# A change to a kernel

A Trainium2 kernel in raw Bass. Each change is traced through the code before it is run; then its result is given, and at the end why.

## The inputs

From the reference program:

~~~python
kernel_name = 'mk_gnn_preln_d1_gnn_r8_a41c92'
~~~

The reference program's inputs, by name, type and shape:

~~~text
x: float32 [12500, 64]
src: int32 [200000]
dst: int32 [200000]
edge_type_64: int32 [200000]
edge_weight1: float32 [200000, 1]
L0_gnn_basis: float32 [64, 64, 64]
L0_gnn_comp: float32 [64, 64]
L0_gnn_bias: float32 [64]
L0_gnn_res_w: float32 [64, 64]
L0_gnn_res_b: float32 [64]
L0_gnn_gamma: float32 [64]
L0_gnn_beta: float32 [64]
~~~

## The kernel

This version passes the check below. Parts that the changes do not touch are left out, as marked.

~~~python
import math
from contextlib import ExitStack
import concourse.bass as bass
from concourse import mybir
F32 = mybir.dt.float32
I32 = mybir.dt.int32
U8 = mybir.dt.uint8
BF16 = mybir.dt.bfloat16
ALU = mybir.AluOpType
ACT = mybir.ActivationFunctionType
AX = mybir.AxisListType.X
P = 128
BANK = 512
LN_EPS = 1e-5
BN_EPS = 1e-5
GT = 8
GE = GT * P
CLS = 8
NZB = 4
NRB = NZB + 3
ZT = 2
NZS = 8
NY = 36
NOH = 20
NFP = 5
UT = 4
UG = 4
ADD_LATE = 6
TILES_AHEAD, HEADS_AHEAD, HQ = 10, 6, 4
LNT = 14
HEAD, MAIN = 528, 512
HC = 4
FIRST_PARTS = ((0, 1), (1, 3), (3, 8))
FIRST = FIRST_PARTS[-1][1]
HB = 8
NRING = 8
HEAD_ENDS = (215, 304, 373, 431, 482, HEAD)
HEAD_NODES = (5, 6, 7, 8, 9, 9)
SUM_NODES = 256
HALF = 32
NABS = 16
NHOH = 11
NHP = 5
HLAG = 3
REL_STEP = 1
FLUSH_LATE = 8
WIN_BLOCK = 13
WINS = (36, 42, 48, 52, 56, 62, 66, 72, 78, 82)
WIN = max(WINS)
DONE, DONE_STEP = ((176, 9), (187, 11), (194, 12)), 5
FINAL = (12, 0, 1, 2, 3, 4, 5, 6, 7, 8, 9, 10, 11)
POOL_SCALES = (1, 4, 7, 11)
ACT_TAKES = (9, 10)
REGS = 32
ACT_TILES, ACT_EVERY, ACT_LATE = 2, 80, 15
SP_EVERY, SP_FIRST, NSP = 80, 80, 3
X_STEP = 16
DVE_FROM = 24
def rgcn_kernel(nc, x, src, dst, etype, weight, basis, comp, bias, res_w, res_b, gamma, beta, out):
    N, F = x.shape
    E = src.shape[0]
    R = comp.shape[0]
    NT = math.ceil(N / P)
    LAST = N - (NT - 1) * P
    NQ = NT // 2
    NCH = math.ceil(NT * P / BANK)
    NCLS = R // CLS
    NG = math.ceil(E / GE)
    LE = E - (NG - 1) * GE
    NTILES = math.ceil(E / P)
    HG = HEAD // GT
    NGZ = NG - HG
    GA, GB = math.ceil(NGZ / 2), NGZ // 2
    EH = HEAD * P
    HR, EX = MAIN // HC, HEAD - MAIN
    NHB = HEAD // HB
    NHK = len(HEAD_ENDS)
    NZT = NTILES - HEAD
    NLN = NT // LNT
# ... lines 80 to 82 left out
    NU = GT // UT
    units = [range(u * UT, min((u + 1) * UT, NZT)) for u in range(math.ceil(NZT / UT))]
    seq = [(HEAD + t, u, k, len(tiles)) for u, tiles in enumerate(units) for k, t in enumerate(tiles)]
    assert len(seq) == NZT
    unit_end = [n for n, (_, _, k, size) in enumerate(seq) if k == size - 1]
    def window(u):
        return WINS[u // (WIN_BLOCK * NU)]
    IDX_FROM = (FIRST, 64)
    chunk_of = [sum(t >= end for end in HEAD_ENDS) for t in range(HEAD)]
    chunk_from = (0,) + HEAD_ENDS[:-1]
    METAS = ["key", "weight", "half", ("idx", 0), ("rel", 0), ("wgt", 0), ("idx", 1), ("rel", 1), ("wgt", 1), "hstats", "zstats"]
    METAS_AT = 4
    STATS_AT = METAS_AT + len(METAS) + 1
    assert METAS[-1] == "zstats" and STATS_AT + NHK < NCH
    HKEYS_AT, ZROWS_AT = 2, 3
    EPI = 2 * BANK
    NEPI = math.ceil(NT * P / EPI)
# ... lines 100 to 102 left out
    EPI_EARLY = done_from[-1]
    LONE = len(units) // UG * UG
    group_end = [unit_end[u // UG * UG + UG - 1] for u in range(LONE)] + unit_end[LONE:]
# ... lines 106 to 112 left out
    TAIL_ROWS = (N - (NEPI - 1) * EPI) // epi_run[-1]
    assert N % 2 == 0 and (N - (NEPI - 1) * EPI) % epi_run[-1] == 0 and epi_run[-1] == 2 and BANK % epi_run[0] == 0
    DUMP = NT * P
    ROWS = DUMP + P
# ... lines 117 to 129 left out
    HEAD_FROM, HEAD_UNTIL = 4, unit_end[done_unit[0]] - 2 * NOH
# ... lines 131 to 152 left out
    sp_tiles, act_tiles = ([t for t in sorted(owner) if owner[t][0] == q] for q in ("sp", "act"))
    pool_tiles = [t for t in range(NZT) if t not in owner]
    pool_nth = {t: q for q, t in enumerate(pool_tiles)}
    ROW = 4 * F
    table = nc.dram_tensor("z_table", [NCLS * N * CLS, F], F32)
    table_bytes = table[:, :].rearrange("(a n) f -> a (n f)", a=1).bitcast(U8)
    accd = nc.dram_tensor("acc_rows", [ROWS, F], F32)
    hd = nc.dram_tensor("head_rows", [NHB, P, HB * F], F32)
    wd = nc.dram_tensor("w_full", [P, HALF * F], F32)
    with ExitStack() as ctx:
        def sb(name, shape, dt=F32):
            return ctx.enter_context(nc.sbuf_tensor(name, shape, dt))
        def sem(name):
            return ctx.enter_context(nc.semaphore(name))
        ARENA = NT * P + SUM_NODES + 16
        NCLEAR, NSC = math.ceil(ARENA / 2048), SUM_NODES * HALF // 2048
# ... lines 169 to 181 left out
        def rest(size):
            free[0] += size
            assert free[0] <= NCH * BANK
            return rflat[:, free[0] - size:free[0]]
# ... lines 186 to 188 left out
        ab = rest(NABS * 2 * F).rearrange("p (s a f) -> p s a f", s=NABS, f=F)
# ... lines 190 to 193 left out
        HOH = max(HEAD_NODES) * HALF
        hoh = fetched[:, (NSP + ACT_TILES) * F:(NSP + ACT_TILES) * F + NHOH * HOH].rearrange("p (s n) -> p s n", s=NHOH)
# ... lines 196 to 203 left out
        oh = shared[:, NY * F:NY * F + NOH * WIN].rearrange("p (s n) -> p s n", n=WIN)
# ... lines 205 to 215 left out
        rel_all = sb("rel_all", [P, NG * GT])
        wgt_all = sb("wgt_all", [P, NG * GT])
# ... lines 218 to 238 left out
        iota = sb("iota", [P, max(HEAD_NODES) * HALF])
# ... lines 240 to 262 left out
        zps = ctx.enter_context(nc.psum_tensor("zps", [P, NZB, BANK], F32))
        aps = ctx.enter_context(nc.psum_tensor("aps", [P, 2, BANK], F32))
        mps = ctx.enter_context(nc.psum_tensor("mps", [P, 2, BANK], F32))
# ... lines 266 to 289 left out
        s_oh, s_agg, s_acc = sem("s_oh"), sem("s_agg"), sem("s_acc")
        s_hld = [sem(f"s_hld{k}") for k in range(2)]
        s_hc, s_hsq, s_hvar, s_hdev, s_hw, s_hab = (
            sem(n) for n in ("s_hc", "s_hsq", "s_hvar", "s_hdev", "s_hw", "s_hab"))
        s_hoh, s_hagg, s_hadd, s_rel, s_flush, s_hout = (
            sem(n) for n in ("s_hoh", "s_hagg", "s_hadd", "s_rel", "s_flush", "s_hout"))
# ... lines 296 to 302 left out
        CT = BANK // P
        def tiles_of(c):
            return range(c * CT, min((c + 1) * CT, NT))
        def meta_parts(n):
            return 3 if METAS[n] == "hstats" else 2
# ... lines 308 to 318 left out
        def dve_takes(job):
            return job[0] == "z" and job[2] >= DVE_FROM and job[2] % (BANK // P) > 0 and job[1] % 2 == 1
# ... lines 321 to 346 left out
        def bank_of(job):
            return ring_banks[at[job] % NRB]
        def bank_free(e, job):
            n = at[job]
            if n >= NRB:
                e.wait_ge(*nth[jobs[n - NRB]])
            elif n in (NZB, NZB + 1):
                e.wait_ge(s_hidx, len(IDX_FROM))
        NST = NCLS // ZT
        STORES = [(t, h) for t in range(NT) for h in range(NST)]
        zview = table[:, :].rearrange("(n r) f -> n (r f)", r=R)
        def head_due(n):
            return max(0, min(NHB, int((62 + 3.05 * n / 2 - 34) / (1.28 * HB))))
        def store_filled(e, n):
            t, h = STORES[n]
            for i in range(ZT - 2, ZT):
                e.wait_ge(*nth["z", h * ZT + i, t])
        def table_landed(e):
            for k in range(NZS):
                e.wait_ge(s_zst[k], 16 * len(range(k, len(STORES), NZS)))
        def head_stored(e):
            for k in range(NRING):
                e.wait_ge(s_hst[k], 16 * len(range(k, NHB, NRING)))
        def fast_path_flag(e):
            e.wait_ge(s_flag, 1)
            return e.value_load(flag_i[0:1, 0:1], min_val=0, max_val=1)
        places = {}
        def fetch(e, t, r, to, landed):
            ch, g = divmod(seq[t][1] // NU, GA)
            if r % REGS == 0:
                places[t] = [e.alloc_register(f"place{t}_{r + k}") for k in range(REGS)]
                e.load(places[t], last_rows[g:g + 1, ch, r:r + REGS])
            at_byte = e.snap(places[t][r % REGS], donate=True, min_val=0, max_val=(NCLS * N * CLS - 1) * ROW)
            e.dma_start(to[r:r + 1, :].bitcast(U8), table_bytes[:, bass.ds(at_byte, ROW)]).then_inc(landed, 16)
        def head_psum(t):
            return (mps[:, 0, :], mps[:, 1, :], zps[:, 0, :], aps[:, 1, :], zps[:, 2, :])[t % NHP]
        def unit_psum(u):
            if u >= LONE:
                return (aps[:, 0, :], zps[:, 2, :], zps[:, 1, :])[u - LONE]
            return (aps[:, 0, u % UG * WIN:(u % UG + 1) * WIN], zps[:, 1, u % UG * WIN:(u % UG + 1) * WIN])[u // UG % 2]
        def halves_psum(n):
            return (zps[:, 0, :], zps[:, NZB - 1, :], mps[:, 0, :], mps[:, 1, :])[n % NZB]
# ... lines 389 to 391 left out
        def final_psum(n):
            if n in ACT_TAKES:
                return (aps[:, 1, :], mps[:, 1, :])[ACT_TAKES.index(n)]
            return (zps[:, 0, :], zps[:, 1, :], zps[:, 2, :], zps[:, 3, :], aps[:, 0, :])[dve_adds.index(n) % NFP]
        def out_rows(rows, n):
            n0, n1, run = n * EPI, min((n + 1) * EPI, N), epi_run[n]
            return rows[n0:n1, :].rearrange("(i j) f -> i (j f)", j=run), xoflat[0:(n1 - n0) // run, n0 // P * F:(n0 // P + run) * F]
        def load_x(e, n):
            rows, to = out_rows(x, n)
            e.dma_start(to, rows).then_inc(s_xre, 16)
        block = ctx.enter_context(nc.Block())
        @block.sync
        def _(e):
# ... lines 405 to 419 left out
            def store_head(b):
                e.wait_ge(s_hg[b % NRING], 16 * HB * (b // NRING + 1))
                e.dma_start(hd[b, :, :], ring[:, b % NRING, :, :].rearrange("p i f -> p (i f)")).then_inc(s_hst[b % NRING], 16)
            stored = 0
            for n, (t, h) in enumerate(STORES):
# ... lines 425 to 432 left out
                e.dma_start(zview[t * P:t * P + rows, h * ZT * BANK:(h + 1) * ZT * BANK],
                            zst[0:rows, n % NZS, :, :].rearrange("p k n -> p (k n)")).then_inc(s_zst[n % NZS], 16)
            for b in range(stored, NHB):
                store_head(b)
            flag = fast_path_flag(e)
            with e.If(flag < 1):
# ... lines 439 to 441 left out
                for arr, to in ((src, idx_all), (dst, rel_all[:, :].bitcast(I32)), (etype, acc_i), (weight, wgt_all)):
                    e.dma_start(to[:, 0:whole], arr[0:whole * P].rearrange("(t p) -> p t", p=P),
                                allow_slow_non_contiguous=True).then_inc(s_g["ld"], 16)
                    e.dma_start(to[0:E - whole * P, whole:whole + 1], arr[whole * P:E].rearrange("(p t) -> p t", t=1)).then_inc(s_g["ld"], 16)
                    if arr is not weight:
# ... lines 447 to 452 left out
                for a, b in zip(cuts, cuts[1:]):
                    e.dma_start(av[:, a:b], zflat[:, 0:b - a]).then_inc(s_g["clr"], 16)
                e.wait_ge(s_g["add"], 16 * NTILES)
                e.wait_ge(s_g["clr"], 16 * (len(cuts) - 1))
                e.dma_start(xo, accd[0:NT * P, :].rearrange("(t p) f -> p t f", p=P)).then_inc(s_g["back"], 16)
# ... lines 458 to 460 left out
            with e.Else():
# ... lines 462 to 465 left out
                for b in range(2):
                    e.dma_start(hs[:, b, :, :].rearrange("p i f -> p (i f)"), hd[b, :, :]).then_inc(s_hld[b], 16)
                table_landed(e)
                e.wait_ge(s_met, 3)
                for j, t in enumerate(sp_tiles):
                    if j >= NSP:
                        e.wait_ge(s_agg, sp_tiles[j - NSP] + 1)
                    for r in range(P):
                        fetch(e, t, r, sp_rows[:, j % NSP, :], s_sp[j % NSP])
            for k, n in enumerate(dve_adds):
                rows, frm = out_rows(out, n)
                e.wait_ge(s_oc, k + 1)
                e.dma_start(rows, frm).then_inc(s_out, 16)
            e.wait_ge(s_out, 16 * NEPI)
        @block.gpsimd
        def _(e):
# ... lines 482 to 495 left out
            e.iota(iota[:, :], [[1, max(HEAD_NODES) * HALF]], base=0, channel_multiplier=0,
                   allow_small_or_imprecise_dtypes=True).then_inc(s_cst, 1)
            e.iota(dumprow[:, :], [[1, 1]], base=DUMP, channel_multiplier=1,
                   allow_small_or_imprecise_dtypes=True).then_inc(s_cst, 1)
            for t in range(HEAD):
                for k, (a, _) in enumerate(FIRST_PARTS):
# ... lines 502 to 514 left out
            with e.If(flag < 1):
                e.wait_ge(s_g["me"], 1)
                e.wait_ge(s_g["clr"], 16 * math.ceil(ROWS // P * F / 2048))
                with e.Fori(0, NTILES) as t:
# ... lines 519 to 521 left out
                    e.indirect_dma_start(out=gy[:, :], out_offset=None, in_=table[:, :],
                                         in_offset=bass.IndirectOffsetOnAxis(ap=gidx[:, :], axis=0)).then_inc(s_g["y"], 16)
                    e.wait_ge(s_g["sum"], t + 1)
                    e.sem_inc(s_g["go"], 1)
                    e.indirect_dma_start(out=accd[:, :], out_offset=bass.IndirectOffsetOnAxis(ap=gsidx[:, :], axis=0),
                                         in_=gsum[:, :], in_offset=None, compute_op=ALU.add).then_inc(s_g["add"], 16)
                    e.wait_ge(s_g["add"], t * 16 + 16)
            with e.Else():
                e.wait_ge(s_me, len(METAS))
                for q, t in enumerate(pool_tiles):
                    col = seq[t][0]
                    if q >= NY:
                        e.wait_ge(s_agg, pool_tiles[q - NY] + 1)
                    e.indirect_dma_start(out=ys[:, q % NY, :], out_offset=None, in_=table[:, :],
                                         in_offset=bass.IndirectOffsetOnAxis(ap=idx_all[:, col:col + 1], axis=0)
                                         ).then_inc(s_y[q % NY], 16)
            e.wait_ge(s_st, 7)
            for n in pool_scales:
                y = acc[:, n * EPI:n * EPI + epi_width[n]]
                e.tensor_scalar(y, y, bmv[:, 6:7], bmv[:, 8:9], ALU.mult, ALU.add).then_inc(s_scp, 1)
        @block.scalar
        def _(e):
            def head_rows(arr):
                return arr[0:MAIN * P].rearrange("(p n) -> p n", p=HR)
            def extra_rows(arr):
                return arr[MAIN * P:EH].rearrange("(p n) -> p n", p=EX)
            for k, (a, b) in enumerate(FIRST_PARTS):
                e.dma_start(idx_first[:, a:b], src[a * P:b * P].rearrange("(t p) -> p t", p=P),
                            allow_slow_non_contiguous=True).then_inc(s_first[k], 16)
            e.dma_start(hsrc_i[0:HR, :], head_rows(src)).then_inc(s_hsrc, 16)
            e.dma_start(xsrc_i[:, :], extra_rows(src)).then_inc(s_hsrc, 16)
# ... lines 553 to 564 left out
            def take(job, to, frm):
                e.wait_ge(s_pz, at[job] + 1)
                e.activation(to, frm, ACT.Copy).then_inc(s_ez, 1)
            def square(c):
                e.wait_ge(s_xc, c + 1)
                if c >= 2:
                    e.wait_ge(s_var, c - 1)
                e.activation(sq[:, c % 2, :, :], xr[:, c * LNT:(c + 1) * LNT, :], ACT.Square).then_inc(s_sq, 1)
            def deviation(c):
                e.wait_ge(s_var, c + 1)
                e.activation(mom[:, 2, c * LNT:(c + 1) * LNT], mom[:, 1, c * LNT:(c + 1) * LNT], ACT.Sqrt).then_inc(s_dev, 1)
# ... lines 576 to 592 left out
            def second_part(c):
                n = X0 + c
                w = min(BANK, NT * P - c * BANK)
                e.wait_ge(s_rem, n + 1)
                e.activation(xp[F:P, c, 0, 0:w], rem[F:P, n % 2, 0:w], ACT.Copy).then_inc(s_p2, 1)
# ... lines 598 to 635 left out
            with e.If(flag >= 1):
                def clear(to, func=ACT.Copy, **bias):
                    w = to.shape[1]
                    return e.activation(to, ones[:, 0:1].broadcast_to([P, w]), func, scale=0.0, **bias)
# ... lines 640 to 642 left out
                for a in range(0, ARENA, 2048):
                    clear(acc[:, a:min(a + 2048, ARENA)], ACT.Identity, bias=bias_low[:, :]).then_inc(s_acc, 1)
                table_landed(e)
                for a in range(0, SUM_NODES * HALF, 2048):
                    clear(sacc[:, a:a + 2048]).then_inc(s_flush, 1)
                for kind, n, *_ in sums:
# ... lines 649 to 656 left out
                        e.activation(hm[:, n % 2, 2, :], hm[:, n % 2, 1, :], ACT.Sqrt).then_inc(s_hdev, 1)
                    elif kind == "factor":
                        e.wait_ge(s_hw, n + 1)
                        for i in range(HB):
                            t = n * HB + i
                            if t >= NABS:
                                e.wait_ge(s_hagg, t - NABS + 1)
                            for a in range(2):
                                last = e.activation(ab[:, t % NABS, a, :], hs[:, n % 2, i, :], ACT.Relu,
                                                    scale=hw[:, n % 2, 0, i, a:a + 1], bias=hw[:, n % 2, 1, i, a:a + 1])
                            last.then_inc(s_hab, 1)
                        if n + 2 < NHB:
                            e.wait_ge(s_hab, HB * (n + 1))
                            e.dma_start(hs[:, n % 2, :, :].rearrange("p i f -> p (i f)"), hd[n + 2, :, :]).then_inc(s_hld[n % 2], 16)
                    elif kind == "clear" and n + 1 < NHK:
                        for q in range(NSC):
                            e.wait_ge(s_rel, NSC * n + q + 1)
                            part = sacc.rearrange("p (n r) -> p n r", r=HALF)[:, :, q * HALF // NSC:(q + 1) * HALF // NSC]
                            e.activation(part, ones[:, 0:1].unsqueeze(2).broadcast_to([P, SUM_NODES, HALF // NSC]),
# ... lines 676 to 692 left out
            for k, n in enumerate(ACT_TAKES):
# ... lines 694 to 696 left out
                e.wait_ge(s_oca, k + 1)
                e.dma_start(rows, frm).then_inc(s_out, 16)
        @block.vector
        def _(e):
            steps = {s_dv: 0, s_tail: 0, s_g["fix"]: 0}
            def link(ins, s=s_dv):
                steps[s] += 1
                ins.then_inc(s, 1)
                e.wait_ge(s, steps[s])
# ... lines 706 to 709 left out
            e.tensor_copy(xhalf_f[0:EX, :], xsrc_i[:, :]).then_inc(s_hcast, 1)
            def take_main(to_all, r0, r1, b=mps[:, 0, :]):
                return e.tensor_copy(to_all[:, r0 * HC:r1 * HC].rearrange("p (g i) -> p i g", i=HC),
                                     b[:, 0:HC * P].rearrange("p (i g) -> p i g", i=HC)[:, :, r0:r1])
            e.wait_ge(s_hrow, 1)
            take_main(idx_all, 0, IDX_FROM[1] // HC).then_inc(s_hidx, 1)
            take_main(idx_all, IDX_FROM[1] // HC, HR)
            e.tensor_copy(idx_all[:, MAIN:HEAD], mflat[:, HC * P:HC * P + EX]).then_inc(s_hidx, 1)
            def centre(c):
                t0, t1 = c * LNT, (c + 1) * LNT
                e.wait_ge(s_x[c], 32 if c == NLN - 1 else 16)
                link(e.tensor_reduce(mom[:, 0, t0:t1], xr[:, t0:t1, :], AX, ALU.add))
                link(e.tensor_scalar(xmean[:, t0:t1], mom[:, 0, t0:t1], 1.0 / F, None, ALU.mult))
                e.tensor_tensor(xr[:, t0:t1, :], xr[:, t0:t1, :],
                                xmean[:, t0:t1].unsqueeze(2).broadcast_to([P, LNT, F]), ALU.subtract).then_inc(s_xc, 1)
            def variance(c):
                t0, t1 = c * LNT, (c + 1) * LNT
                e.wait_ge(s_sq, c + 1)
                link(e.tensor_reduce(mom[:, 1, t0:t1], sq[:, c % 2, :, :], AX, ALU.add))
                e.tensor_scalar(mom[:, 1, t0:t1], mom[:, 1, t0:t1], 1.0 / F, LN_EPS, ALU.mult, ALU.add).then_inc(s_var, 1)
            def scale(c):
                t0, t1 = c * LNT, (c + 1) * LNT
                e.wait_ge(s_dev, c + 1)
                e.reciprocal(xfac[:, t0:t1], mom[:, 2, t0:t1]).then_inc(s_ln, 1)
            def duplicate(c):
                t0, t1 = c * BANK // P, min((c + 1) * BANK // P, NT)
                e.wait_ge(s_ln, math.ceil(t1 / LNT))
                if c >= 2:
                    e.wait_ge(s_pz, at["x", c - 2] + 1)
                e.tensor_tensor(xdup[:, c % 2, 0:t1 - t0, :, :],
                                xr[:, t0:t1, :].unsqueeze(2).broadcast_to([P, t1 - t0, 2, F]),
                                xfac[:, t0:t1].unsqueeze(2).unsqueeze(3).broadcast_to([P, t1 - t0, 2, F]),
                                ALU.mult).then_inc(s_dup, 1)
# ... lines 743 to 772 left out
            def stats_of_head(b):
                for k, to in ((0, base_h), (1, span_h)):
                    e.tensor_copy(to[:, 0:MAIN].rearrange("p (g i) -> p i g", i=HC),
                                  b[k][0:1, 0:HC * P].rearrange("p (i g) -> p i g", i=HC)[:, :, 0:HR])
                    last = e.tensor_copy(to[:, MAIN:HEAD], b[2][0:1, k * EX:(k + 1) * EX])
                last.then_inc(s_me, 1)
                link(e.engine_nop())
            def stats_of_chunk(k):
                a, b = chunk_from[k], HEAD_ENDS[k]
                e.tensor_reduce(over[:, k:k + 1], span_h[:, a:b], AX, ALU.max)
                link(e.tensor_reduce(chunk_f[:, k:k + 1], base_h[:, a:b], AX, ALU.min))
                link(e.tensor_scalar(base_h[:, a:b], base_h[:, a:b], chunk_f[:, k:k + 1], float(HALF), ALU.subtract, ALU.mult))
                link(e.tensor_reduce(over[:, NHK + k:NHK + k + 1], base_h[:, a:b], AX, ALU.max))
                e.tensor_scalar(over[:, k:k + 1], over[:, k:k + 1], float(HEAD_NODES[k] - 1), None, ALU.subtract)
                link(e.tensor_scalar(over[:, NHK + k:NHK + k + 1], over[:, NHK + k:NHK + k + 1],
                                     float((SUM_NODES - HEAD_NODES[k]) * HALF), None, ALU.subtract))
            spans = over[:, 2 * NHK:2 * NHK + NU * len(WINS)].rearrange("p (h k) -> p h k", h=NU)
            undone = over[:, 2 * NHK + NU * len(WINS):]
            def stats_of_groups(b):
                e.tensor_copy(base_i[:, :].rearrange("p (g h) -> p h g", h=NU),
                              b[0][0:1, 0:NU * NGZ].rearrange("p (h g) -> p h g", h=NU))
                e.tensor_reduce(spans, b[1][0:1, 0:NU * NGZ].rearrange("p (h k g) -> p h k g", h=NU, g=WIN_BLOCK),
                                AX, ALU.max).then_inc(s_me, 1)
# ... lines 796 to 809 left out
            def keys_of(rows, tiles, dst_of, ety_of, mod_of, key, half, low, high):
                def by_tile(a):
                    return a[0:rows, :].rearrange("p (c n) -> p c n", c=tiles)
                e.tensor_reduce(low, by_tile(dst_of), AX, ALU.min)
                link(e.tensor_reduce(high, by_tile(dst_of), AX, ALU.max))
                link(e.tensor_tensor(high, high, low, ALU.subtract))
                e.tensor_scalar(mod_of[0:rows, :], ety_of[0:rows, :], HALF - 1, None, ALU.bitwise_and)
                link(e.tensor_tensor(by_tile(key), by_tile(dst_of), low.unsqueeze(2).broadcast_to([rows, tiles, P]), ALU.subtract))
                e.tensor_scalar(half[0:rows, :], ety_of[0:rows, :], float(HALF), None, ALU.is_ge)
                return e.scalar_tensor_tensor(out=key[0:rows, :], in0=key[0:rows, :], scalar=float(HALF), in1=mod_of[0:rows, :],
                                              op0=ALU.mult, op1=ALU.add)
            def keys_of_head():
                e.wait_ge(s_hin, 16 * 6)
                keys_of(EX, 1, xdst_i, xety_i, xmod_i, xkey_f, xhalf_f, xspan[:, 0:1], xspan[:, 1:2])
                keys_of(HR, HC, hdst_i, hety_i, hmod_i, hkey_f, hhalf_f,
                        hspan[0:HR, 0, :], hspan[0:HR, 1, :]).then_inc(s_met, 1)
            def rows_of_table(ch, g):
                def parts(a):
                    return a[0:g, ch, :].rearrange("p (h n) -> p h n", h=NU)
                low, high, span = (gstat[0:g, ch, k, :] for k in range(3))
                e.wait_ge(s_zin, 16 * 18)
                e.tensor_reduce(low, parts(dst_i), AX, ALU.min)
                link(e.tensor_reduce(high, parts(dst_i), AX, ALU.max))
                e.tensor_tensor(parts(rel_f), parts(dst_i), low.unsqueeze(2).broadcast_to([g, NU, UT * P]), ALU.subtract)
                e.tensor_tensor(span, high, low, ALU.subtract)
                link(e.scalar_tensor_tensor(out=idx_f[0:g, ch, :], in0=src_i[0:g, ch, :], scalar=float(R),
                                            in1=ety_i[0:g, ch, :], op0=ALU.mult, op1=ALU.add))
                e.tensor_scalar(last_rows[0:g, ch, :], idx_f[0:g, ch, GE - P:GE], float(ROW), None, ALU.mult).then_inc(s_met, 1)
# ... lines 838 to 857 left out
            def products(c):
                for n in range(c * CT * NST, min((c + 1) * CT, NT) * NST):
                    t, h = STORES[n]
                    rows = LAST if t == NT - 1 else P
                    mine = [i for i in range(ZT) if dve_takes(("z", h * ZT + i, t))]
                    if mine:
                        e.wait_ge(s_zst[n % NZS], 16 * (n // NZS))
                    for i in mine:
                        job = ("z", h * ZT + i, t)
                        e.wait_ge(s_pz, at[job] + 1)
                        e.tensor_copy(zst[0:rows, n % NZS, i, :], bank_of(job)[0:rows, :]).then_inc(s_dz, 1)
# ... lines 869 to 896 left out
            def moments(n):
                w = epi_width[n]
                y = acc[:, n * EPI:n * EPI + w]
                e.wait_ge(s_e1, n + 1)
                e.scalar_tensor_tensor(out=y, in0=halves_psum(n)[:, 0:w], scalar=0.0, in1=res[:, n, 0:w],
                                       op0=ALU.max, op1=ALU.add).then_inc(s_ey, 1)
                e.wait_ge(s_ey, n + 1)
                e.bn_stats(bst[:, n, :], y if n < NEPI - 1 else y[:, 0:TAIL_ROWS]).then_inc(s_bst, 1)
# ... lines 905 to 914 left out
            with e.If(flag < 1):
# ... lines 916 to 924 left out
                with e.Fori(0, NTILES) as t:
                    e.tensor_copy(gdst[:, 0:1], rel_all[:, bass.ds(t, 1)])
                    e.tensor_copy(gdst[:, 1:2], wgt_all[:, bass.ds(t, 1)]).then_inc(s_g["mul"], 1)
                    e.wait_ge(s_g["mul"], t * 4 + 1)
                    e.tensor_scalar(gdstb[:, :], ones[:, :], gdst[:, 0:1], None, ALU.mult).then_inc(s_g["bcast"], 1)
                    e.wait_ge(s_g["row"], t + 1)
                    e.tensor_scalar(geq[:, :], mps[:, 0, 0:P], gdst[:, 0:1], None, ALU.is_equal).then_inc(s_g["mul"], 1)
                    e.tensor_tensor(gnum[:, 1:2], dumprow[:, :], gdst[:, 0:1], ALU.subtract)
                    e.wait_ge(s_g["mul"], t * 4 + 2)
                    e.scalar_tensor_tensor(out=gjunk[:, :], in0=geq[:, :], scalar=1.0, in1=lower[:, :],
                                           op0=ALU.mult, op1=ALU.mult, accum_out=gnum[:, 0:1]).then_inc(s_g["mul"], 1)
                    e.wait_ge(s_g["mul"], t * 4 + 3)
                    e.tensor_scalar(gnum[:, 2:3], gnum[:, 0:1], 0.0, None, ALU.is_gt).then_inc(s_g["mul"], 1)
# ... lines 938 to 941 left out
                    e.wait_ge(s_g["y"], t * 16 + 16)
                    e.tensor_scalar(gyn[:, :], gy[:, :], gdst[:, 1:2], None, ALU.mult).then_inc(s_g["tc"], 1)
                    e.wait_ge(s_g["mm"], t + 1)
                    e.tensor_copy(gsum[:, :], mps[:, 1, 0:F]).then_inc(s_g["sum"], 1)
                for q in range(NQ):
                    e.wait_ge(s_g["tp"], q + 1)
                    e.tensor_scalar(acc[0:F, 2 * q * P:(2 * q + 1) * P], aps[0:F, q % 2, 0:P], cols[0:F, 0:1], None, ALU.add)
                    e.tensor_scalar(acc[F:P, (2 * q + 1) * P:(2 * q + 2) * P], aps[F:P, q % 2, 0:P], cols[F:P, 0:1], None,
                                    ALU.add).then_inc(s_g["back"], 1)
                e.engine_nop().then_inc(s_sum, 1)
                for n in range(EPI_EARLY):
                    moments(n)
            with e.Else():
                regs = [[e.alloc_register(f"off{k}_{i}") for i in range(HB)] for k in range(2)]
                bases = [e.alloc_register(f"base{k}") for k in range(GT)]
                added, heads = [0], []
                def add_up(u):
                    added[0] += 1
                    if u % GT == 0:
                        e.load(bases[0:min(GT, NGZ * NU - u)], base_i[0:1, u:min(u + GT, NGZ * NU)])
                    base = e.snap(bases[u % GT], min_val=0, max_val=N - 1)
                    e.wait_ge(s_agg, group_end[u] + 1)
                    e.wait_ge(s_acc, u + NCLEAR)
                    win = acc[:, bass.ds(base, window(u))]
                    e.tensor_tensor(win, win, unit_psum(u)[:, 0:window(u)], ALU.add).then_inc(s_acc, 1)
                def add_head(t):
                    b, i = divmod(t, HB)
                    w = HEAD_NODES[chunk_of[t]] * HALF
                    off = e.snap(regs[b % 2][i], min_val=0, max_val=SUM_NODES * HALF - w)
                    e.wait_ge(s_hagg, t + 1)
                    e.wait_ge(s_hadd, t)
                    e.wait_ge(s_flush, NSC * (chunk_of[t] + 1))
                    win = sacc[:, bass.ds(off, w)]
                    e.tensor_tensor(win, win, head_psum(t)[:, 0:w], ALU.add).then_inc(s_hadd, 1)
                def one_hot(t):
                    col, u, _, _ = seq[t]
                    w = window(u)
                    if t >= NOH:
                        e.wait_ge(s_agg, t - NOH + 1)
                    e.tensor_scalar(oh[:, t % NOH, 0:w], iota[:, 0:w], rel_all[:, col:col + 1], wgt_all[:, col:col + 1],
                                    ALU.is_equal, ALU.mult).then_inc(s_oh, 1)
                def head_one_hot(t):
                    w = HEAD_NODES[chunk_of[t]] * HALF
                    if t >= NHOH:
                        e.wait_ge(s_hagg, t - NHOH + 1)
                    e.tensor_scalar(hoh[:, t % NHOH, 0:w], iota[:, 0:w], rel_all[:, t:t + 1], wgt_all[:, t:t + 1],
                                    ALU.is_equal, ALU.mult).then_inc(s_hoh, 1)
                e.wait_ge(s_ez, emptied[s_ez])
                for t in range(TILES_AHEAD):
                    one_hot(t)
                for t in range(HEADS_AHEAD):
                    head_one_hot(t)
                for kind, t, *_ in sums:
# ... lines 995 to 1002 left out
                    elif kind == "centre":
# ... lines 1004 to 1006 left out
                        link(e.tensor_reduce(hm[:, b % 2, 0, :], rows, AX, ALU.add), s_tail)
                        e.tensor_scalar(hm[:, b % 2, 0, :], hm[:, b % 2, 0, :], -1.0 / F, None, ALU.mult).then_inc(s_hc, 1)
                    elif kind == "spread":
                        e.load(regs[t % 2], off_i[0:1, t * HB:(t + 1) * HB])
                        e.wait_ge(s_hsq, t + 1)
                        e.tensor_scalar(hm[:, t % 2, 1, :], hm[:, t % 2, 1, :], 1.0 / F, LN_EPS, ALU.mult, ALU.add).then_inc(s_hvar, 1)
                    elif kind == "factor":
                        e.wait_ge(s_hdev, t + 1)
                        c = slice(t * HB, (t + 1) * HB)
                        link(e.reciprocal(hm[:, t % 2, 2, :], hm[:, t % 2, 2, :]), s_tail)
                        if t >= 2:
                            e.wait_ge(s_hab, HB * (t - 1))
                        link(e.tensor_tensor(hw[:, t % 2, 0, :, 1], half_all[:, c], hm[:, t % 2, 2, :], ALU.mult), s_tail)
                        link(e.tensor_tensor(hw[:, t % 2, 0, :, 0], hm[:, t % 2, 2, :], hw[:, t % 2, 0, :, 1], ALU.subtract), s_tail)
                        e.tensor_tensor(hw[:, t % 2, 1, :, :], hw[:, t % 2, 0, :, :],
                                        hm[:, t % 2, 0, :].unsqueeze(2).broadcast_to([P, HB, 2]), ALU.mult).then_inc(s_hw, 1)
                    elif kind == "head":
                        if t + HEADS_AHEAD < HEAD:
                            head_one_hot(t + HEADS_AHEAD)
                        heads.append(t)
                        while len(heads) > HLAG:
                            add_head(heads.pop(0))
                    elif kind == "drain" and heads:
                        add_head(heads.pop(0))
                    elif kind == "flush":
                        base = e.value_load(chunk_i[0:1, t:t + 1], min_val=0, max_val=N - 1)
                        e.wait_ge(s_rel, NSC * (t + 1))
                        e.wait_ge(s_acc, NCLEAR + added[0])
                        win = acc[0:F, bass.ds(base, SUM_NODES)]
                        e.tensor_tensor(win, win, zps[0:F, NZB - 1, 0:SUM_NODES], ALU.add).then_inc(s_hout, 1)
                        e.wait_ge(s_hout, t + 1)
                while added[0] < len(units):
# ... lines 1039 to 1047 left out
            e.scalar_tensor_tensor(out=bmv[:, 3:4], in0=bmv[:, 2:3], scalar=bmv[:, 2:3],
                                   in1=bmv[:, 1:2], op0=ALU.mult, op1=ALU.add).then_inc(s_st, 1)
            e.wait_ge(s_st, 4)
            e.reciprocal(bmv[:, 5:6], bmv[:, 4:5]).then_inc(s_st, 1)
            e.wait_ge(s_st, 5)
            e.tensor_tensor(bmv[:, 6:7], bmv[:, 5:6], cols[:, 2:3], ALU.mult).then_inc(s_st, 1)
            e.wait_ge(s_st, 6)
            e.scalar_tensor_tensor(out=bmv[:, 8:9], in0=bmv[:, 0:1], scalar=bmv[:, 6:7], in1=cols[:, 3:4],
                                   op0=ALU.mult, op1=ALU.subtract, reverse1=True).then_inc(s_st, 1)
            e.wait_ge(s_xre, 16 * NEPI)
            for n in dve_adds:
                t0, k = 8 * n, epi_width[n] // P * 2
                e.wait_ge(s_o, FINAL.index(n) + 1)
                e.tensor_tensor(xo[:, t0:t0 + k, :], xo[:, t0:t0 + k, :],
                                final_psum(n)[:, 0:k * F].rearrange("p (t f) -> p t f", f=F), ALU.add).then_inc(s_oc, 1)
        @block.tensor
        def _(e):
            def transpose(to, frm, k):
                return e.matmul(to, lhsT=frm, rhs=ident[0:k, 0:k], is_transpose=True, start=True, stop=True)
            def bank(job):
                bank_free(e, job)
                return bank_of(job)
            def head_tiles(frm, extra):
                for i in range(HC):
                    transpose(mflat[:, i * P:i * P + HR], frm[0:HR, i * P:(i + 1) * P], HR)
                return transpose(mflat[:, HC * P:HC * P + EX], extra[0:EX, :], EX)
# ... lines 1074 to 1089 left out
            def transposed_x(c):
                b = bank(("x", c))
                t0, t1 = c * BANK // P, min((c + 1) * BANK // P, NT)
                e.wait_ge(s_dup, c + 1)
                for t in range(t0, t1):
                    last = transpose(b[:, (t - t0) * P:(t - t0 + 1) * P],
                                     xdup[:, c % 2, t - t0, :, :].rearrange("p a f -> p (a f)"), P)
                last.then_inc(s_pz, 1)
            def three_parts(to, stationary, moving):
                for a, (px, pw) in enumerate(((0, 0), (0, 1), (1, 2))):
                    last = e.matmul(to, lhsT=stationary(px, pw), rhs=moving(px, pw), start=(a == 0), stop=(a == 2))
                return last
            def product(c, t):
                b = bank(("z", c, t))
                ch, n0 = divmod(t * P, BANK)
                if c == 0 and n0 == 0:
                    e.wait_ge(s_xo, ch + 1)
                    e.wait_ge(s_p2, X0 + ch + 1)
                three_parts(b, lambda px, pw: xp[:, ch, px, n0:n0 + P],
                            lambda px, pw: wp[:, pw, c * CLS:(c + 1) * CLS, :].rearrange("p r f -> p (r f)")).then_inc(s_pz, 1)
            def residual(c):
                b = bank(("r", c))
                run = epi_run[c]
                for ch in range(2 * c, min(2 * c + 2, NCH)):
                    nodes = min(BANK, NT * P - ch * BANK)
                    i0 = (ch - 2 * c) * BANK // run
                    for h in range(2):
                        last = three_parts(
                            b[h * F:(h + 1) * F, 0:epi_width[c]].rearrange("p (q i) -> p q i", i=P)[:, :, i0:i0 + nodes // run],
                            lambda px, pw: wp[:, pw, R, :],
                            lambda px, pw: xp[:, ch, px, 0:nodes].rearrange("p (i q a) -> p a q i", a=2, q=run // 2)[:, h])
                last.then_inc(s_pz, 1)
# ... lines 1122 to 1169 left out
            def sum_halves(n):
                if n == 0:
                    e.wait_ge(s_ez, emptied[s_ez])
                    e.wait_ge(s_me, len(METAS))
                if n >= NZB:
                    e.wait_ge(s_ey, n - NZB + 1)
                w = epi_width[n]
                both = acc[:, n * EPI:n * EPI + 2 * w].rearrange("p (i q a) -> p a q i", a=2, q=epi_run[n] // 2)
                for h in range(2):
                    last = e.matmul(halves_psum(n)[h * F:(h + 1) * F, 0:w], lhsT=stack2[:, :], rhs=both[:, h],
                                    start=True, stop=True)
                last.then_inc(s_e1, 1)
            flag = fast_path_flag(e)
            with e.If(flag < 1):
                e.wait_ge(s_g["me"], 1)
                e.wait_ge(s_ez, emptied[s_ez])
                with e.Fori(0, NTILES) as t:
                    e.wait_ge(s_g["bcast"], t + 1)
                    transpose(mps[:, 0, 0:P], gdstb[:, :], P).then_inc(s_g["row"], 1)
                    e.wait_ge(s_g["tc"], t + 1)
                    e.matmul(mps[:, 1, 0:F], lhsT=geq[:, :], rhs=gyn[:, :], start=True, stop=True).then_inc(s_g["mm"], 1)
                e.wait_ge(s_g["back"], 16)
                for q in range(NQ):
                    if q >= 2:
                        e.wait_ge(s_g["back"], 16 + q - 1)
                    transpose(aps[:, q % 2, 0:P], xo[:, 2 * q:2 * q + 2, :].rearrange("p t f -> p (t f)"), P).then_inc(s_g["tp"], 1)
                e.wait_ge(s_sum, 1)
                for n in range(EPI_EARLY):
                    sum_halves(n)
            with e.Else():
                by_relation = sacc.rearrange("p (n r) -> p r n", r=HALF)
                e.wait_ge(s_ez, emptied[s_ez])
                for kind, t, *r in sums:
                    if kind == "tile":
# ... lines 1204 to 1208 left out
                        if t in pool_nth:
                            q = pool_nth[t]
                            e.wait_ge(s_y[q % NY], 16 * (q // NY + 1))
                            rows = ys[:, q % NY, :]
                        elif owner[t][0] == "sp":
                            j = owner[t][1]
                            e.wait_ge(s_sp[j % NSP], 16 * P * (j // NSP + 1))
                            rows = sp_rows[:, j % NSP, :]
                        else:
                            j = owner[t][1]
                            e.wait_ge(s_act[j], 16 * P)
                            rows = act_rows[:, j, :]
                        if k == 0:
                            e.wait_ge(s_oh, unit_end[u] + 1)
                        h, w = (k % 2) * F, window(u)
                        e.matmul(unit_psum(u)[h:h + F, 0:w], lhsT=rows, rhs=oh[:, t % NOH, 0:w],
                                 start=(k < 2), stop=(k >= size - 2)).then_inc(s_agg, 1)
                        if t in epi_after:
                            n = epi_after.index(t)
                            if n in done_from:
                                e.wait_ge(s_acc, done_unit[done_from.index(n)] + 1 + NCLEAR)
                                e.wait_ge(s_hout, NHK)
                            sum_halves(n)
                    elif kind == "head":
                        w = HEAD_NODES[chunk_of[t]] * HALF
                        if t % HQ == 0:
                            e.wait_ge(s_hab, min(t + HQ, HEAD))
                            e.wait_ge(s_hoh, min(t + HQ, HEAD))
                        if t >= NHP:
                            e.wait_ge(s_hadd, t - NHP + 1)
                        e.matmul(head_psum(t)[:, 0:w], lhsT=ab[:, t % NABS, :, :].rearrange("p a f -> p (a f)"),
                                 rhs=hoh[:, t % NHOH, 0:w], start=True, stop=True).then_inc(s_hagg, 1)
                    elif kind == "relations":
                        if r[0] == 0:
                            e.wait_ge(s_wf, 16)
                            e.wait_ge(s_hadd, HEAD_ENDS[t])
                            if t:
                                e.wait_ge(s_hout, t)
# ... lines 1247 to 1255 left out
            def begin_with_x(n):
                return e.matmul(final_psum(n), lhsT=ident[:, :], rhs=out_rows(x, n)[1], start=True, stop=False)
            begin_with_x(ACT_TAKES[0])
            e.wait_ge(s_st, 1)
            e.matmul(mps[:, 0, 0:2], lhsT=wmean[:, :], rhs=halves[:, :], start=True, stop=True)
            e.matmul(mps[:, 0, 2:3], lhsT=wdiff[:, :], rhs=halves[:, 0:1], start=True, stop=True).then_inc(s_st, 1)
            begin_with_x(ACT_TAKES[1])
            for i, n in enumerate(FINAL):
# ... lines 1264 to 1276 left out
_INS = ["x", "src", "dst", "edge_type_64", "edge_weight1", "L0_gnn_basis", "L0_gnn_comp", "L0_gnn_bias",
        "L0_gnn_res_w", "L0_gnn_res_b", "L0_gnn_gamma", "L0_gnn_beta"]
def kernel(**inputs):
# ... lines 1280 to 1284 left out
    for name in _INS:
# ... lines 1286 to 1289 left out
        args.append(nc.dram_tensor(f"in_{name}", a.shape, mybir.dt.from_np(a.dtype), kind="ExternalInput").ap())
    shape = inputs["x"].shape
    args.append(nc.dram_tensor("out_x", shape, F32, kind="ExternalOutput").ap())
# ... lines 1293 to 1296 left out
~~~

## The check

Each version is built for the chip and then run in the instruction-level simulator with its race detector on. The run must end, and the outputs must be finite and agree with the reference within bounds. A version can fail by a data race, a semaphore race, a deadlock, NaN or inf, wrong values, a read of memory that it has not written, or a refusal by the build. The simulator fills memory that was never written with NaN and refuses most reads of bytes that still belong to an earlier tile.

## Change 1, to the kernel above

~~~diff
--- before.py
+++ after.py
@@ -40,8 +40,7 @@
 HALF = 32
 NABS = 16
 NHOH = 11
-NHP = 5
-HLAG = 3
+HLAG = 6
 REL_STEP = 1
 FLUSH_LATE = 8
 WIN_BLOCK = 13
@@ -90,6 +89,14 @@
     IDX_FROM = (FIRST, 64)
     chunk_of = [sum(t >= end for end in HEAD_ENDS) for t in range(HEAD)]
     chunk_from = (0,) + HEAD_ENDS[:-1]
+    unit_of = [u for _, u, _, _ in seq]
+    head_width = [nodes * HALF for nodes in HEAD_NODES]
+    head_slots = [10 if 2 * w <= BANK else 5 for w in head_width]
+    head_lag = [HLAG if slots == 10 else HLAG // 2 for slots in head_slots]
+    head_last = [t + 1 == HEAD_ENDS[chunk_of[t]] or (t - chunk_from[chunk_of[t]] + 1) % (head_slots[chunk_of[t]] // 5 * 2) == 0
+                 for t in range(HEAD)]
+    head_said = [sum(head_last[:t]) + 1 for t in range(HEAD)]
+    assert HEAD % HQ == 0 and HB % HQ == 0 and HEAD_ENDS[-1] == HEAD
     METAS = ["key", "weight", "half", ("idx", 0), ("rel", 0), ("wgt", 0), ("idx", 1), ("rel", 1), ("wgt", 1), "hstats", "zstats"]
     METAS_AT = 4
     STATS_AT = METAS_AT + len(METAS) + 1
@@ -379,7 +386,9 @@
             at_byte = e.snap(places[t][r % REGS], donate=True, min_val=0, max_val=(NCLS * N * CLS - 1) * ROW)
             e.dma_start(to[r:r + 1, :].bitcast(U8), table_bytes[:, bass.ds(at_byte, ROW)]).then_inc(landed, 16)
         def head_psum(t):
-            return (mps[:, 0, :], mps[:, 1, :], zps[:, 0, :], aps[:, 1, :], zps[:, 2, :])[t % NHP]
+            half, k = divmod((t - chunk_from[chunk_of[t]]) % head_slots[chunk_of[t]], 5)
+            b = (mps[:, 0, :], mps[:, 1, :], zps[:, 0, :], aps[:, 1, :], zps[:, 2, :])[k]
+            return b[:, half * (BANK // 2):half * (BANK // 2) + head_width[chunk_of[t]]]
         def unit_psum(u):
             if u >= LONE:
                 return (aps[:, 0, :], zps[:, 2, :], zps[:, 1, :])[u - LONE]
@@ -469,7 +478,7 @@
                 e.wait_ge(s_met, 3)
                 for j, t in enumerate(sp_tiles):
                     if j >= NSP:
-                        e.wait_ge(s_agg, sp_tiles[j - NSP] + 1)
+                        e.wait_ge(s_agg, unit_of[sp_tiles[j - NSP]] + 1)
                     for r in range(P):
                         fetch(e, t, r, sp_rows[:, j % NSP, :], s_sp[j % NSP])
             for k, n in enumerate(dve_adds):
@@ -530,8 +539,8 @@
                 e.wait_ge(s_me, len(METAS))
                 for q, t in enumerate(pool_tiles):
                     col = seq[t][0]
-                    if q >= NY:
-                        e.wait_ge(s_agg, pool_tiles[q - NY] + 1)
+                    if q >= NY and (q == NY or unit_of[pool_tiles[q - NY]] > unit_of[pool_tiles[q - NY - 1]]):
+                        e.wait_ge(s_agg, unit_of[pool_tiles[q - NY]] + 1)
                     e.indirect_dma_start(out=ys[:, q % NY, :], out_offset=None, in_=table[:, :],
                                          in_offset=bass.IndirectOffsetOnAxis(ap=idx_all[:, col:col + 1], axis=0)
                                          ).then_inc(s_y[q % NY], 16)
@@ -660,13 +669,14 @@
                         for i in range(HB):
                             t = n * HB + i
                             if t >= NABS:
-                                e.wait_ge(s_hagg, t - NABS + 1)
+                                e.wait_ge(s_hagg, head_said[t - NABS])
                             for a in range(2):
                                 last = e.activation(ab[:, t % NABS, a, :], hs[:, n % 2, i, :], ACT.Relu,
                                                     scale=hw[:, n % 2, 0, i, a:a + 1], bias=hw[:, n % 2, 1, i, a:a + 1])
-                            last.then_inc(s_hab, 1)
+                            if i % HQ == HQ - 1:
+                                last.then_inc(s_hab, 1)
                         if n + 2 < NHB:
-                            e.wait_ge(s_hab, HB * (n + 1))
+                            e.wait_ge(s_hab, HB // HQ * (n + 1))
                             e.dma_start(hs[:, n % 2, :, :].rearrange("p i f -> p (i f)"), hd[n + 2, :, :]).then_inc(s_hld[n % 2], 16)
                     elif kind == "clear" and n + 1 < NHK:
                         for q in range(NSC):
@@ -960,7 +970,7 @@
                     if u % GT == 0:
                         e.load(bases[0:min(GT, NGZ * NU - u)], base_i[0:1, u:min(u + GT, NGZ * NU)])
                     base = e.snap(bases[u % GT], min_val=0, max_val=N - 1)
-                    e.wait_ge(s_agg, group_end[u] + 1)
+                    e.wait_ge(s_agg, unit_of[group_end[u]] + 1)
                     e.wait_ge(s_acc, u + NCLEAR)
                     win = acc[:, bass.ds(base, window(u))]
                     e.tensor_tensor(win, win, unit_psum(u)[:, 0:window(u)], ALU.add).then_inc(s_acc, 1)
@@ -968,24 +978,28 @@
                     b, i = divmod(t, HB)
                     w = HEAD_NODES[chunk_of[t]] * HALF
                     off = e.snap(regs[b % 2][i], min_val=0, max_val=SUM_NODES * HALF - w)
-                    e.wait_ge(s_hagg, t + 1)
+                    e.wait_ge(s_hagg, head_said[t])
                     e.wait_ge(s_hadd, t)
                     e.wait_ge(s_flush, NSC * (chunk_of[t] + 1))
                     win = sacc[:, bass.ds(off, w)]
-                    e.tensor_tensor(win, win, head_psum(t)[:, 0:w], ALU.add).then_inc(s_hadd, 1)
+                    e.tensor_tensor(win, win, head_psum(t), ALU.add).then_inc(s_hadd, 1)
                 def one_hot(t):
-                    col, u, _, _ = seq[t]
+                    col, u, k, size = seq[t]
                     w = window(u)
                     if t >= NOH:
-                        e.wait_ge(s_agg, t - NOH + 1)
-                    e.tensor_scalar(oh[:, t % NOH, 0:w], iota[:, 0:w], rel_all[:, col:col + 1], wgt_all[:, col:col + 1],
-                                    ALU.is_equal, ALU.mult).then_inc(s_oh, 1)
+                        e.wait_ge(s_agg, unit_of[t - NOH] + 1)
+                    made = e.tensor_scalar(oh[:, t % NOH, 0:w], iota[:, 0:w], rel_all[:, col:col + 1], wgt_all[:, col:col + 1],
+                                           ALU.is_equal, ALU.mult)
+                    if k == size - 1:
+                        made.then_inc(s_oh, 1)
                 def head_one_hot(t):
                     w = HEAD_NODES[chunk_of[t]] * HALF
                     if t >= NHOH:
-                        e.wait_ge(s_hagg, t - NHOH + 1)
-                    e.tensor_scalar(hoh[:, t % NHOH, 0:w], iota[:, 0:w], rel_all[:, t:t + 1], wgt_all[:, t:t + 1],
-                                    ALU.is_equal, ALU.mult).then_inc(s_hoh, 1)
+                        e.wait_ge(s_hagg, head_said[t - NHOH])
+                    made = e.tensor_scalar(hoh[:, t % NHOH, 0:w], iota[:, 0:w], rel_all[:, t:t + 1], wgt_all[:, t:t + 1],
+                                           ALU.is_equal, ALU.mult)
+                    if t % HQ == HQ - 1:
+                        made.then_inc(s_hoh, 1)
                 e.wait_ge(s_ez, emptied[s_ez])
                 for t in range(TILES_AHEAD):
                     one_hot(t)
@@ -1015,7 +1029,7 @@
                         c = slice(t * HB, (t + 1) * HB)
                         link(e.reciprocal(hm[:, t % 2, 2, :], hm[:, t % 2, 2, :]), s_tail)
                         if t >= 2:
-                            e.wait_ge(s_hab, HB * (t - 1))
+                            e.wait_ge(s_hab, HB // HQ * (t - 1))
                         link(e.tensor_tensor(hw[:, t % 2, 0, :, 1], half_all[:, c], hm[:, t % 2, 2, :], ALU.mult), s_tail)
                         link(e.tensor_tensor(hw[:, t % 2, 0, :, 0], hm[:, t % 2, 2, :], hw[:, t % 2, 0, :, 1], ALU.subtract), s_tail)
                         e.tensor_tensor(hw[:, t % 2, 1, :, :], hw[:, t % 2, 0, :, :],
@@ -1024,7 +1038,7 @@
                         if t + HEADS_AHEAD < HEAD:
                             head_one_hot(t + HEADS_AHEAD)
                         heads.append(t)
-                        while len(heads) > HLAG:
+                        while len(heads) > head_lag[chunk_of[t]]:
                             add_head(heads.pop(0))
                     elif kind == "drain" and heads:
                         add_head(heads.pop(0))
@@ -1219,10 +1233,12 @@
                             e.wait_ge(s_act[j], 16 * P)
                             rows = act_rows[:, j, :]
                         if k == 0:
-                            e.wait_ge(s_oh, unit_end[u] + 1)
+                            e.wait_ge(s_oh, u + 1)
                         h, w = (k % 2) * F, window(u)
-                        e.matmul(unit_psum(u)[h:h + F, 0:w], lhsT=rows, rhs=oh[:, t % NOH, 0:w],
-                                 start=(k < 2), stop=(k >= size - 2)).then_inc(s_agg, 1)
+                        last = e.matmul(unit_psum(u)[h:h + F, 0:w], lhsT=rows, rhs=oh[:, t % NOH, 0:w],
+                                        start=(k < 2), stop=(k >= size - 2))
+                        if k == size - 1:
+                            last.then_inc(s_agg, 1)
                         if t in epi_after:
                             n = epi_after.index(t)
                             if n in done_from:
@@ -1232,12 +1248,14 @@
                     elif kind == "head":
                         w = HEAD_NODES[chunk_of[t]] * HALF
                         if t % HQ == 0:
-                            e.wait_ge(s_hab, min(t + HQ, HEAD))
-                            e.wait_ge(s_hoh, min(t + HQ, HEAD))
-                        if t >= NHP:
-                            e.wait_ge(s_hadd, t - NHP + 1)
-                        e.matmul(head_psum(t)[:, 0:w], lhsT=ab[:, t % NABS, :, :].rearrange("p a f -> p (a f)"),
-                                 rhs=hoh[:, t % NHOH, 0:w], start=True, stop=True).then_inc(s_hagg, 1)
+                            e.wait_ge(s_hab, t // HQ + 1)
+                            e.wait_ge(s_hoh, t // HQ + 1)
+                        if t - chunk_from[chunk_of[t]] >= head_slots[chunk_of[t]]:
+                            e.wait_ge(s_hadd, t - head_slots[chunk_of[t]] + 1)
+                        last = e.matmul(head_psum(t), lhsT=ab[:, t % NABS, :, :].rearrange("p a f -> p (a f)"),
+                                        rhs=hoh[:, t % NHOH, 0:w], start=True, stop=True)
+                        if head_last[t]:
+                            last.then_inc(s_hagg, 1)
                     elif kind == "relations":
                         if r[0] == 0:
                             e.wait_ge(s_wf, 16)
~~~

### Trace

1. Diff, in order.
- Constants: `NHP` goes, `HLAG` becomes 6.
- New tables: `unit_of`, `head_width`, `head_slots`, `head_lag`, `head_last`, `head_said`.
- `head_psum`: two half-bank slots per bank for narrow chunks, over mps 0, mps 1, zps 0, aps 1, zps 2.
- SP, Pool, `add_up`, `one_hot`: waits on `s_agg` count units instead of tiles.
- `s_oh` counts units.
- `s_hab` and `s_hoh` count blocks of `HQ` = 4 heads.
- `s_hagg` counts groups of heads given by `head_last`.
- PE heads: the wait on `s_hadd` uses `head_slots` and is skipped at the start of each chunk.

2. Tables. `HEAD_NODES` (5,6,7,8,9,9) times 32 gives widths 160, 192, 224, 256, 288, 288. Twice the width fits in 512 for the first four, so `head_slots` is 10,10,10,10,5,5, and the lag is 6,6,6,6,3,3. The second half starts at column 256, and 256 + 256 = 512 ends inside the bank. A 5-slot chunk gives `half` = 0 only. The shapes of `win` and `head_psum(t)` agree at `w`. No access leaves the bank.

3. Group counts. In a 10-slot chunk `head_last` is true at local index 3, 7, 11, ... and at the chunk's end; in a 5-slot chunk it is true at 1, 3, 5, ... and at the end. `head_said[t] = sum(head_last[:t]) + 1` is the number of the first increment at or after t. For t = 0..3 it is 1, given by matmul 3; for t = 4 it is 2, given by matmul 7. Tile 214 ends chunk 0 and increments, and chunk 1 restarts its grouping. The TensorE page of the Trainium skill says that matmuls complete in program order, so the last one's increment covers the group.

4. Units. `if k == size - 1: last.then_inc(s_agg, 1)` gives one increment per unit, so `unit_of[x] + 1` covers tile x. `one_hot(20)` waits for unit 0, which is done at tile 3; ten tiles ahead leaves room. `group_end[u]` is a unit's last tile, so the translated count is exact. PE at k = 0 waits `s_oh >= u + 1`, which is given by the unit's last one-hot. That closes.

5. Pool. A wait is skipped when `unit_of[pool_tiles[q - NY]]` equals that of the previous slot. Could a gather overwrite a slot still being read? At q = 36 the wait is always made. At an omitted wait the same queue has already passed the same unit count, and `s_agg` only rises. The skip is closed by the condition's `q == NY or ... >`. SP slots reuse after the whole earlier unit.

6. Head blocks. ACT increments `s_hab` at i = 3 and 7: two per `HB`, so `HB // HQ * (n + 1)` is 2, 4, ..., which matches the 132 increments in all. PE at t = 0 waits 1, at t = 524 waits 132. `s_hoh` also reaches 132. ACT at t = 16 waits `head_said[0]` = 1, so matmul 0 has read `ab` slot 0. `head_one_hot(11)` waits the same count for hoh slot 0. Those close.

7. Is there a cycle? At DVE head t the one-hot t + 6 needs at most matmul t - 2. That matmul needs one-hots to t + 1, already made through t + 5, and in a 10-slot chunk adds through t - 12; the DVE has done adds through t - 7. In a 5-slot chunk it needs adds through t - 7 and has them through t - 4. `add_head(t)` runs at head t + 6 and needs matmul t + 3. No cycle appears.

8. Chunk change. `if t - chunk_from[chunk_of[t]] >= head_slots[chunk_of[t]]` skips the wait for the first 10 or 5 heads. What orders head 215 against the add of tile 210, both in mps bank 0? The relations branch, `e.wait_ge(s_hadd, HEAD_ENDS[t])`, can do it, if relations precede the next chunk's heads. The order of `sums` is built in lines left out, so this stays undecided.

9. Same-bank pairs inside a chunk. Tile 0: `divmod(0, 5)` gives half 0, k = 0: mps bank 0, columns 0 to 159. Tile 5: half 1, k = 0: mps bank 0, columns 256 to 415. Bytes are disjoint, but the bank is one.
Matmul 5 has local index 5 < 10, so it waits on no `s_hadd`. The DVE add of tile 0 waits `s_hagg >= 1`, met after matmul 3. Nothing orders PE's write for tile 5 against the DVE read of tile 0: matmul 5 does not wait for the add, and the add does not wait for matmul 5.

10. Does `HLAG` = 6 order them? The DVE pops tile 0 at its own head 6 step. The one-hot 12 made there waits `head_said[1]` = 1, matmul 3 again. PE may be at matmul 4 when the DVE starts; matmul 5 then starts while `win + head_psum(0)` streams 160 columns. The lag is program order on the DVE only, not a wait on PE.

11. A middle trip. Tile 25 (local slot 5, mps bank 0 high half) waits `s_hadd >= 16`, so tiles 0 to 15 are added. Tile 20 (slot 0, low half) is not covered. Its add waits `head_said[20]` = 6, given by matmul 23. Matmul 25 and add 20 are unordered. In the last chunk, 5 slots and one tile per bank, `s_hadd >= t - 4` covers the bank's former tile.

12. Is disjointness of columns enough? The PSUM page of the Trainium skill says that a TensorE write and a VectorE read in one bank and quadrant collide even at disjoint columns, and that readers can get wrong data. Both accesses span all 128 partitions, so all four quadrants are shared. The unit path holds its reads back to `group_end[u]`, so a packed bank's group is finished before any of it is read; the head path now has no such wait. The old code gave each head a bank and waited for that bank's add five tiles later.

13. Weighing. Counts, shapes and cycles close. Step 9 is an unordered PE write and DVE read of one PSUM bank, recurring through chunks 0 to 3 and possible from head 5 on. The chunk start of step 8 is a second, undecided exposure of the same class. The forecast is a race reported as a PSUM bank conflict; the remaining doubt is whether the detector judges by bank or only by bytes.

Verdict before the run: it fails with a data race (chance of passing: 37 in 100).

### Result

The version failed with a data race.

~~~text
PsumBankConflict: PSUM bank conflict (core 0): DVE READ(mps) and the earlier PE WRITE(mps) both use PSUM bank 6, partitions 0-31, and nothing orders them: the earlier instruction is PE instruction #2836 and engine DVE is only synchronized with PE instructions through #2831.
Prior Instruction I-30226 :  PE Matmult out=[dt.float32@mps_set+256:[[1024, 128], [1, 160]]] in=[dt.float32@wp_set+1760:[[6240, 128], [1, 160]], dt.float32@res_set+10880:[[12800, 128], [1, 128]]] start_tensor_calc=True stop_tensor_calc=True tile_size=(128, 128) tile_position=(0, 0) 
Current Instruction I-14353 : DVE TensorTensor out=[dt.float32@zst_set:R[DVE_tmp_14356][[8192, 128], [1, 160]]] in=[dt.float32@zst_set:R[DVE_tmp_14356][[8192, 128], [1, 160]], dt.float32@mps_set:[[1024, 128], [1, 160]]] op=AluOpType.add  update:S[s_hadd]++1
~~~

## Trying a fix

Step 9 found it: PE #2836 writes `mps_set+256`, 160 wide, the slot of tile 5, while the DVE add reads `mps_set` at column 0, ordered only through #2831. Bank-mates must share a PE group, and reuse must wait for both adds, including across step 8's chunk change.

~~~diff
--- before.py
+++ after.py
@@ -387,5 +387,5 @@
             e.dma_start(to[r:r + 1, :].bitcast(U8), table_bytes[:, bass.ds(at_byte, ROW)]).then_inc(landed, 16)
         def head_psum(t):
-            half, k = divmod((t - chunk_from[chunk_of[t]]) % head_slots[chunk_of[t]], 5)
+            k, half = divmod((t - chunk_from[chunk_of[t]]) % head_slots[chunk_of[t]], head_slots[chunk_of[t]] // 5)
             b = (mps[:, 0, :], mps[:, 1, :], zps[:, 0, :], aps[:, 1, :], zps[:, 2, :])[k]
             return b[:, half * (BANK // 2):half * (BANK // 2) + head_width[chunk_of[t]]]
@@ -1251,6 +1251,7 @@
                             e.wait_ge(s_hab, t // HQ + 1)
                             e.wait_ge(s_hoh, t // HQ + 1)
-                        if t - chunk_from[chunk_of[t]] >= head_slots[chunk_of[t]]:
-                            e.wait_ge(s_hadd, t - head_slots[chunk_of[t]] + 1)
+                        first, slots = chunk_from[chunk_of[t]], head_slots[chunk_of[t]]
+                        if t >= slots:
+                            e.wait_ge(s_hadd, max(first, t - (t - first) % (slots // 5) + slots // 5 - slots))
                         last = e.matmul(head_psum(t), lhsT=ab[:, t % NABS, :, :].rearrange("p a f -> p (a f)"),
                                         rhs=hoh[:, t % NHOH, 0:w], start=True, stop=True)
~~~

Adjacent local tiles now share a bank; groups of four contain whole pairs, so an add follows both writes. Local tile 10 waits for both adds of tiles 0 and 1. In a 10-slot chunk the DVE has added through s - 7 at head s, while the matmul its one-hot needs asks at most through s - 11, so no cycle appears inside such a chunk. The added chunk-start wait could deadlock if the left-out order of `sums` puts heads before the drains, though relations likely precede them. Chance of passing: 82 in 100.

The patched version gave wrong values.

~~~text
output 0 (12500, 64): relative error 1.657e-01 (under 2e-2 is asked for); farthest at (15, 53): 2.5528311729431152 for 19.120689392089844
~~~

### A second try, on top of the first

The bank conflict is gone and wrong values, which it hid, now show: 2.5528311729431152 for 19.120689392089844 at (15, 53). No counted wait covers the two sets in `regs`. The `spread` step of block b + 2 reloads `regs[b % 2]`, in DVE program order. Tile 8b + 7 was added at head 8b + 10 under a lag of 3; under 6 it is added at head 8b + 13. The place of `spread` in `sums` is left out, but a reload between those heads is likely. The last tiles of block b would then add at offsets of block b + 2, inside `sacc`, where no race shows. A repair must keep a block's offsets until its last add. Since adds run in tile order, loading them at a block's first add does so without more registers.

~~~diff
--- before.py
+++ after.py
@@ -978,4 +978,6 @@
                     b, i = divmod(t, HB)
                     w = HEAD_NODES[chunk_of[t]] * HALF
+                    if i == 0:
+                        e.load(regs[b % 2], off_i[0:1, b * HB:(b + 1) * HB])
                     off = e.snap(regs[b % 2][i], min_val=0, max_val=SUM_NODES * HALF - w)
                     e.wait_ge(s_hagg, head_said[t])
@@ -1022,5 +1024,4 @@
                         e.tensor_scalar(hm[:, b % 2, 0, :], hm[:, b % 2, 0, :], -1.0 / F, None, ALU.mult).then_inc(s_hc, 1)
                     elif kind == "spread":
-                        e.load(regs[t % 2], off_i[0:1, t * HB:(t + 1) * HB])
                         e.wait_ge(s_hsq, t + 1)
                         e.tensor_scalar(hm[:, t % 2, 1, :], hm[:, t % 2, 1, :], 1.0 / F, LN_EPS, ALU.mult, ALU.add).then_inc(s_hvar, 1)
~~~

Each block's offsets are now loaded just before its first add, and the next load into that set comes sixteen adds later, so no lag can mismatch them. The load comes after the place of the old one, so `off_i` is already written. The risk is that the left-out lines reuse `off_i` late, or that the wrong sums come from another left-out place; both weigh less than the fit of a doubled lag with an unguarded register reload. Chance of passing: 84 in 100.

The patched version passed the check.

The patched version passed and cures both faults; it was not run on a chip. It keeps half-bank slots and lag 6. Where a 10-slot chunk reuses its slots, PE waits for one add more at each even slot, and the offsets are no longer loaded early. That `spread` reloads too soon was a guess at left-out lines; the pass bears it out without showing its place. The chunk-start wait, `max(first, ...)`, may be spare.

## Why change 1 failed

The PSUM page of the Trainium skill gives the deciding rule: bank and quadrant count, not bytes. It measured collisions at disjoint columns, with wrong reads, so a chip would be harmed when the two accesses overlap (not run). Before the change each head had a bank to itself, and `e.wait_ge(s_hadd, t - NHP + 1)` held PE until that bank's former head was added.

The runs bear out a second fault. A register set read later in the same program keeps its value only until the next `e.load` into it, and no semaphore or memory check sees an early reload. `regs` has two sets, chosen by block parity, so each add had to come before the reload two blocks on. What protected them was `HLAG` = 3 together with the place of `spread` in `sums`, which is built in lines left out. The longer lag likely took a block's last adds past that reload; the pass after only the load was moved supports this.

The trace in hindsight. The forecast of a data race was right, and step 9 decided it. Step 10 rightly refused the lag as an order between engines, and step 12 named the bank rule.

The result settles step 13's doubt: the check judges by bank, since the columns are disjoint. Step 8 rested on the order of `sums` in left-out lines. The first run did not flag a chunk's start, but it stopped at the first conflict, and the patched version waits there, so step 8 stays open.

The trace looked at what the longer lag does to semaphores and cycles, not at what it does to `regs`. Step 7 placed `add_head(t)` at head t + 6 and could have asked there which `spread` loads lie in between. Step 4's "leaves room" also rested partly on left-out calls of `one_hot`.

To carry over. When a change packs two tiles into one PSUM bank at disjoint columns, check that every PE write and every access by another engine to the same bank and quadrant are ordered, one way or the other, even when their columns are disjoint. A lag in one engine's program is not such a wait. When a lag grows, check also that every register set read by the delayed work is still unchanged by then.
